# A change to a kernel

A Trainium2 kernel in raw Bass. Each change is traced through the code before it is run; then its result is given, and at the end why.

## The inputs

The reference program's inputs, by name, type and shape:

~~~text
x: float32 [4, 1024, 512]
itok_B_0_15: int32 [4]
itok_B_0_7: int32 [4]
condB_tauraws: float32 [4]
cond_256: float32 [4, 128]
condB_bn2: float32 [4]
cond_1024: float32 [4, 512]
L0_cond_fc1_w: float32 [2048, 512]
L0_cond_fc1_b: float32 [2048]
L0_cond_fc2_w: float32 [384, 2048]
L0_cond_fc2_b: float32 [384]
L0_cond_experts_w: float32 [16, 128, 2048]
L0_cond_experts_b: float32 [16, 128]
L1_cond_weight: float32 [8, 512, 512]
L1_cond_bias: float32 [8, 512]
L2_cond_tau_ctx: float32 []
L2_cond_Wg: float32 [512, 1024]
L2_cond_bg: float32 [512]
L2_cond_Wn1: float32 [128, 512]
L2_cond_bn1: float32 [128]
L2_cond_Wsoma: float32 [512, 512]
L2_cond_bsoma: float32 [512]
L2_cond_Wtemp: float32 [512, 512]
L2_cond_btemp: float32 [512]
L2_cond_Wout: float32 [512, 512]
L2_cond_gamma: float32 [512]
L2_cond_beta: float32 [512]
L3_cond_weight: float32 [16, 512, 512]
L3_cond_bias: float32 [16, 512]
~~~

## The kernel

This version passes the check below. Parts that the changes do not touch are left out, as marked.

~~~python
import numpy as np
import concourse.bass as bass
from concourse import mybir
from contextlib import ExitStack
F32 = mybir.dt.float32
F32R = mybir.dt.float32r
I32 = mybir.dt.int32
ALU = mybir.AluOpType
ACT = mybir.ActivationFunctionType
AX = mybir.AxisListType
P = 128
B, SEQ, DIM = 4, 1024, 512
HID, EXPERTS, SUBJECTS = 2048, 16, 8
TAUS = 4
TOK = 512
HALVES = SEQ // TOK
NT = B * HALVES
KC = DIM // P
HC = HID // P
SH = KC - 1
# ... lines 21 to 26 left out
        self.eng, self.seen = eng, {}
    def wait_ge(self, sem, value):
        if value > self.seen.get(sem.name, 0):
            self.seen[sem.name] = value
            self.eng.wait_ge(sem, value)
def build(nc, x, tok16, tok8, small, fc1_w, fc2_w, exp_w, exp_b, l1_w, l1_b, wg, wn1, wsoma, wtemp, wout,
          l3_w, l3_b, out):
    x2_dram = nc.dram_tensor("x2_dram", [NT, P, KC, TOK], F32, kind="Internal").ap()
    x2hl_dram = nc.dram_tensor("x2hl_dram", [NT, KC, P, 2, 1 + TOK], F32, kind="Internal").ap()
    mod_dram = nc.dram_tensor("mod_dram", [NT, TAUS, TOK], F32, kind="Internal").ap()
# ... lines 37 to 40 left out
    l3w_dram = nc.dram_tensor("l3w_dram", [B * KC, 2, P, DIM], F32, kind="Internal").ap()
    ctx = ExitStack()
    with ctx:
# ... lines 44 to 52 left out
        def sem(name):
            return ctx.enter_context(nc.semaphore(name))
# ... lines 55 to 79 left out
        temporal = place("temporal", 160, [KC, TOK])
# ... lines 81 to 90 left out
        x3_lo = [place(f"x3_lo{s}", at, [KC, TOK], F32R) for s, at in enumerate(xt_at)]
# ... lines 92 to 101 left out
        idx = const("idx", 2 * B, I32)
# ... lines 103 to 106 left out
        exp_b_sb = const("exp_b_sb", B)
        l1_b_sb = const("l1_b_sb", B * KC)
        l3_b_sb = const("l3_b_sb", B * KC)
# ... lines 110 to 122 left out
        bank = [ctx.enter_context(nc.psum_tensor(f"bank{i}", [P, TOK], F32)) for i in range(8)]
        acc = bank[0:KC]
# ... lines 125 to 167 left out
        s_pe = {k: sem("s_pe_" + k) for k in
                ("L1", "N1", "SO", "MO", "WG", "TE", "OU", "SS", "L3")}
# ... lines 170 to 205 left out
        s_x3lo = sem("s_x3lo")
        s_y = sem("s_y")
        s_out = [sem(f"s_out{s}") for s in range(2)]
        UNITS = NT * HC
        LAST = NT - 1
        TAIL = HC * LAST
        CONST_UNIT = HC + 1
        L1_UNIT = 4
        X2_UNIT = L1_UNIT + KC + 1
        SPLIT_UNIT = HC - 3
        def fc1_no(j):
            return j if j < 2 else 2 * j - 2
        def fc2_no(j):
            return 2 * j + 3 if j < HC - 2 else HC + j
        EXP_AT = (5, 6, 9, 13)
        ROUND = 13 + 2 * KC
        FIRST = 2 * HC + KC
        def exp_no(b, q):
            return FIRST + ROUND * (b - 1) + EXP_AT[q // KC]
        def l1_no(b, c):
            if b == 0:
                return 2 * HC + c
            return FIRST + ROUND * b - KC + c - (2 if b == B - 1 else 0)
        PARKED = [("WG", 0), ("WG", 1), ("WG", 2), ("WG", 3), ("N1", 0), ("WG", 4), ("WG", 5), ("WG", 6), ("WG", 7),
                  ("SO", 0), ("SO", 1), ("SO", 2), ("SO", 3)]
        PARKED += [(k, c) for k in ("TE", "OU") for c in range(KC)] + [("L3", c) for c in range(B * KC)]
        PARKED_AT = {part: p for p, part in enumerate(PARKED)}
        MADE = [p for p, (k, _) in enumerate(PARKED) if k in ("WG", "OU", "L3")]
        PARKED_UNITS = (2, 3, 4, 5, 6, 13, 14, HC, HC + 1, HC + 2, HC + 4, HC + 5, HC + 6)
        def parked_no(p):
            b, k = divmod(p, 13)
            return FIRST + ROUND * b + k + 2 * (k >= 5) + (k >= 7) + (k >= 10)
        def parked_in_unit(t, j):
            b, odd = divmod(t + 1, HALVES)
            unit = j if odd == 0 else j + HC
            if 0 < t < LAST and unit in PARKED_UNITS:
                p = 13 * (b - 1) + PARKED_UNITS.index(unit)
                if p < len(PARKED):
                    return p
            return None
        NO_OF_PARKED = {parked_no(p): p for p in range(len(PARKED))}
        STAGED = l1_no(B - 1, KC - 1) + 1
        def parked_dram(p):
            k, c = PARKED[p]
            return dict(WG=wg_dram, N1=wn1_dram, SO=wsoma_dram, TE=wtemp_dram, OU=wout_dram, L3=l3w_dram)[k][c]
        def stage_of(n):
            return stage_early[n] if n < EARLY else stage[n % 2]
        twofold = {fc2_no(j) for j in range(HC)}
        s_loaded, n_loaded = {}, {}
        at_slot = [0, 0]
        for n in range(STAGED):
            size = 32 if n in twofold else 16
            if n < EARLY:
                s_loaded[n], n_loaded[n] = s_early[n], size
            else:
                at_slot[n % 2] += size
                s_loaded[n], n_loaded[n] = s_st[n % 2], at_slot[n % 2]
        def blocks(st, a, z):
            return st[:, :].rearrange("p (c n) -> p c n", n=P)[:, a:z, :]
        def fc1_bank(u):
            return bank[KC + u % 2]
        def l1_bank(t, m):
            return bank[(6, 7, 6, 7 if t < LAST - 1 else 6)[m] if t < LAST else m]
        def l1_unit(t, m):
            return L1_UNIT + m + (t == LAST - 1 and m == KC - 1)
        def x2_unit(t):
            return X2_UNIT + (t == LAST - 1)
        def n1_bank(i):
            return bank[5 if i > 1 else 7]
        def mo_bank(i):
            return bank[5 if i > 1 else 7]
        def wg_bank(i, m):
            return bank[((4, 5, 6, 7) if i else (7, 6, 7, 6))[m]]
        def te_bank(m):
            return bank[m]
        def so_bank(m):
# ... lines 282 to 287 stand in the diff
            return ts_hi if i < LAST else spikes_hi_late
        def x2_at(i, c):
            return (KC * i + c) % SLOTS
        def use_no(i, c):
            return (KC * i + c) // SLOTS + 1
        def o_of_tile(i):
            return o_sb if i < LAST - 1 else o_late if i < LAST else temporal
        def x3_hi_of_tile(i):
            return x3_hi if i < LAST - 1 else x3_hi_late if i < LAST else ts_hi
        def l3w_of_tile(i, c):
            return l3w_hl[c] if i < LAST - 1 else l3w_last[c]
        def mo_split_no(i):
            return max(0, i - 2)
        def ss_split_no(i):
            return min(i, LAST - 1 - 1)
        last_squares = (sumsq, drive[0], drive[1], gated)
        def square_of(i, m):
            if i == LAST:
                return last_squares[m][:, :]
            return te_bank(m)[:, :] if i < LAST - 1 else sq_late[:, m, :]
        def rows_stored(i):
            return (s_mst_first, 16 * (i + 1)) if i < 2 else (s_mst, 16 * (i - 1))
        def rows_loaded(i, h):
            return (s_mld_first[h], 16 * (i + 1)) if i < 2 else (s_mld[h], 16 * (i - 1))
        def tracel_no(i, c, d):
            return TAUS * KC * (i // HALVES) + TAUS * c + d + 1
        block = ctx.enter_context(nc.Block())
        @block.sync
        def _(eng):
            on = Once(eng)
            def load_fc1(j):
                n = fc1_no(j)
                if n >= EARLY + 2:
                    on.wait_ge(s_stlo, n - 1)
                eng.dma_start(blocks(stage_of(n), 0, KC), fc1_w[j]).then_inc(s_loaded[n], 16)
            load_fc1(0)
            for c in range(KC):
                eng.dma_start(x_raw[0][:, c, :], x[0, :, c, :]).then_inc(s_x0[c], 16)
            load_fc1(1)
            load_fc1(2)
            on.wait_ge(s_idx, 32)
            expert = [nc.sync.value_load(idx[0:1, b:b + 1], min_val=0, max_val=EXPERTS - 1) for b in range(B)]
            subject = [nc.sync.value_load(idx[0:1, B + b:B + b + 1], min_val=0, max_val=SUBJECTS - 1)
                       for b in range(B)]
            def load_fc2(j):
                n = fc2_no(j)
                if n >= EARLY + 2:
                    on.wait_ge(s_stlo, n - 1)
                eng.dma_start(blocks(stage_of(n), 0, SH), fc2_w[j]).then_inc(s_loaded[n], 16)
                eng.dma_start(blocks(stage_of(n), SH, KC),
                              exp_w[bass.ds(expert[0], 1), :, j:j + 1, :].rearrange("e p a n -> p (e a) n")
                              ).then_inc(s_loaded[n], 16)
            def store_parked(p):
                n = parked_no(p)
                on.wait_ge(s_sthi, n + 1)
                on.wait_ge(s_psthi, 16 * p)
                eng.dma_start(parked_dram(p)[0], stage_hi[:, :].bitcast(F32)).then_inc(s_psthi, 16)
                on.wait_ge(s_stlo, n + 1)
                eng.dma_start(parked_dram(p)[1], stage_lo[n % 2][:, :].bitcast(F32)).then_inc(s_pstlo, 16)
            def staging_free(n):
                if n - 2 in NO_OF_PARKED:
                    p = NO_OF_PARKED[n - 2]
                    store_parked(p)
                    on.wait_ge(s_pstlo, 16 * (p + 1))
                else:
                    on.wait_ge(s_stlo, n - 1)
            def load_exp(b, q):
                n = exp_no(b, q)
                staging_free(n)
                eng.dma_start(blocks(stage_of(n), 0, KC),
                              exp_w[bass.ds(expert[b], 1), :, q:q + KC, :].rearrange("e p a n -> p (e a) n")
# ... lines 359 to 365 left out
            def load_parked(p):
                n, (k, c) = parked_no(p), PARKED[p]
                if k == "L3":
# ... lines 369 to 397 left out
            def load_wout(c):
                on.wait_ge(s_pe["L1"], KC * NT)
# ... lines 400 to 408 left out
            def load_xt(i):
# ... lines 410 to 413 left out
                elif i == 2:
                    on.wait_ge(s_x2lo, KC * NT)
                else:
                    on.wait_ge(s_pe["L3"], KC * (i - 2))
                on.wait_ge(s_x2st, 16 * (NT if i >= 2 else i + 1))
                eng.dma_start(xt[i % 3][:, :, :], x2_dram[i]).then_inc(s_xt[i % 3], 16)
            def load_slot(i, c):
# ... lines 421 to 433 left out
                if i % HALVES:
                    on.wait_ge(s_halo[c], 16 * (i // HALVES + 1))
                else:
                    on.wait_ge(s_zero, 16 * KC * B)
                s = x2_at(i, c)
                eng.dma_start(x2_slot[s][:, :, LEAD - 1:].bitcast(F32), x2hl_dram[i, c]).then_inc(s_slot[s], 16)
            def load_l3w(b):
                for c in range(KC):
                    if b == B - 1:
                        on.wait_ge(s_pe["WG"], KC * LAST + 1 + c // 2)
                    elif b:
                        on.wait_ge(s_pe["L3"], KC * HALVES * b)
# ... lines 446 to 448 left out
                    elif c == 2:
                        on.wait_ge(s_pstlo, 16 * len(PARKED))
                        on.wait_ge(s_stlo, STAGED)
                    else:
                        on.wait_ge(s_fc2, UNITS)
                    eng.dma_start(l3w_of_tile(HALVES * b, c)[:, :, :].bitcast(F32), parked("L3", KC * b + c)).then_inc(s_l3w[c], 16)
            load_fc2(0)
            for j in range(3, HC):
                load_fc1(j)
                load_fc2(j - 2)
                if j == 8:
                    load_x(1)
            load_fc2(HC - 2)
            load_fc2(HC - 1)
            for c in range(KC):
                load_l1(0, c)
            for b in range(1, B):
                p = 13 * (b - 1)
                load_parked(p)
                if b > 1:
                    load_x(2 * b - 1)
                for k in range(1, 5):
                    load_parked(p + k)
                load_exp(b, 0)
                load_exp(b, KC)
                store_x2(2 * b - 2)
                load_parked(p + 5)
                load_x(2 * b)
                load_parked(p + 6)
                load_exp(b, 2 * KC)
                for k in range(7, 10):
                    load_parked(p + k)
                load_exp(b, 3 * KC)
                for k in range(10, 13):
                    if p + k < len(PARKED):
                        load_parked(p + k)
                for c in range(KC):
                    load_l1(b, c)
                    if c == 2:
                        store_x2(2 * b - 1)
            load_x(LAST)
            load_wn1()
            for c in range(KC):
                load_slot(0, c)
            load_wg(0)
            load_xt(0)
            store_x2(LAST - 1)
            for m in range(1, KC):
                load_wg(m)
            for c in range(KC):
                load_wsoma(c)
            for c in range(KC):
                load_wtemp(c)
            for c in range(KC):
                load_slot(1, c)
            load_xt(1)
            for c in range(KC):
                load_wout(c)
            store_x2(LAST)
            for c in range(KC):
                on.wait_ge(s_x2lo, KC * LAST + c + 1)
                eng.dma_start(x2hl_dram[LAST, c, :, :, 1:1 + TOK], x_hl[LAST % 2][:, :, c, :].bitcast(F32)
                              ).then_inc(s_hl7[c], 16)
            load_xt(2)
            load_l3w(0)
            for r in range(1, NT + 2):
                if r + 1 < NT:
                    load_slot(r + 1, 0)
                    load_slot(r + 1, 1)
                if r >= 2:
                    i = r - 2
# ... lines 520 to 525 stand in the diff
                    if i + 3 < NT:
                        load_xt(i + 3)
                    if i % HALVES and i < LAST - 2:
                        load_l3w((i + 1) // HALVES)
# ... lines 530 to 537 stand in the diff
                on.wait_ge(s_hlst[c], 16 * LAST)
                on.wait_ge(s_halo[c], 16 * B)
        @block.gpsimd
        def _(eng):
            on = Once(eng)
            eng.dma_start(idx[0:1, 0:B], tok16).then_inc(s_idx, 16)
            eng.dma_start(idx[0:1, B:2 * B], tok8).then_inc(s_idx, 16)
            eng.dma_start(small_sb[:, :], small).then_inc(s_small, 16)
            eng.memset(zeros[:, :], 0.0).then_inc(s_id, 1)
            eng.memset(ident[:, :], 0.0).then_inc(s_id, 1)
            on.wait_ge(s_id, 2)
            eng.affine_select(out=ident[:, :], in_=ident[:, :], compare_op=ALU.not_equal, fill=1.0, base=0,
                              pattern=[[-1, P]], channel_multiplier=1).then_inc(s_id, 1)
            on.wait_ge(s_idx, 32)
            expert = [nc.gpsimd.value_load(idx[0:1, b:b + 1], min_val=0, max_val=EXPERTS - 1) for b in range(B)]
            subject = [nc.gpsimd.value_load(idx[0:1, B + b:B + b + 1], min_val=0, max_val=SUBJECTS - 1)
                       for b in range(B)]
            for b in range(B):
                eng.dma_start(exp_b_sb[:, b:b + 1], exp_b[bass.ds(expert[b], 1), :].rearrange("e p -> p e")
                              ).then_inc(s_pick, 16)
                eng.dma_start(l1_b_sb[:, b * KC:(b + 1) * KC],
                              l1_b[bass.ds(subject[b], 1), :, :].rearrange("e p c -> p (e c)")
                              ).then_inc(s_pick, 16)
                eng.dma_start(l3_b_sb[:, b * KC:(b + 1) * KC],
                              l3_b[bass.ds(expert[b], 1), :, :].rearrange("e p c -> p (e c)")
                              ).then_inc(s_pick, 16)
            def store_halo_zero(t):
                for c in range(KC):
                    eng.dma_start(x2hl_dram[t, c, :, :, 0:1], zeros[:, :].rearrange("p (a n) -> p a n", n=1),
                                  allow_slow_non_contiguous=True).then_inc(s_zero, 16)
            def store_hl(t, c):
                on.wait_ge(s_x2lo, KC * t + c + 1)
                eng.dma_start(x2hl_dram[t, c, :, :, 1:1 + TOK], x_hl[t % 2][:, :, c, :].bitcast(F32)
                              ).then_inc(s_hlst[c], 16)
                if t % HALVES == 0:
                    eng.dma_start(x2hl_dram[t + 1, c, :, :, 0:1], x_hl[t % 2][:, :, c, TOK - 1:TOK].bitcast(F32),
                                  allow_slow_non_contiguous=True).then_inc(s_halo[c], 16)
            def modulation(i):
                on.wait_ge(s_mod, i + 1)
                eng.tensor_scalar(mod_row[0:TAUS, :], mod_row[0:TAUS, :], 2.0, None, ALU.add).then_inc(s_mod2, 1)
                on.wait_ge(s_mod2, i + 1)
                eng.dma_start(mod_dram[i], mod_row[0:TAUS, :]).then_inc(s_mst_first, 16)
                on.wait_ge(*rows_stored(i))
                if i:
                    on.wait_ge(s_drive, KC * TAUS * i)
                else:
                    on.wait_ge(s_fc2, TAIL + 6)
                for h in range(2):
                    eng.dma_start(mod_t[:, 2 * h:2 * h + 2, :],
                                  mod_dram[i:i + 1, 2 * h:2 * h + 2, :].to_broadcast([P, 2, TOK])
                                  ).then_inc(s_mld_first[h], 16)
            def last_columns(i):
                for c in range(KC):
                    for d in range(TAUS):
                        on.wait_ge(s_trace, TAUS * (KC * i + c) + d + 1)
                        traced = drive[d % 2][:, :] if d else temporal[:, c, :]
                        eng.tensor_copy(trace_last[:, TAUS * c + d:TAUS * c + d + 1], traced[:, TOK - 1:TOK]
                                        ).then_inc(s_tracel, 1)
            for t in range(0, NT, HALVES):
                store_halo_zero(t)
            for t in range(1, NT):
                for j in range(HC):
                    if t == LAST and j == x2_unit(LAST - 1):
                        modulation(0)
                    if x2_unit(t - 1) <= j < x2_unit(t - 1) + 2:
                        store_hl(t - 1, 2 * (j - x2_unit(t - 1)))
                        store_hl(t - 1, 2 * (j - x2_unit(t - 1)) + 1)
            for i in range(NT):
                if i % HALVES == 0:
                    last_columns(i)
                if i == 0:
# ... lines 609 to 613 left out
        def _(eng):
# ... lines 615 to 624 left out
            def exp_hi(b, q):
                n = exp_no(b, q)
                on.wait_ge(s_fc2, HC * (HALVES * b - 1) + q + KC)
                copy_hi(n, wa[:, q:q + KC, 0, NB - 1, :], blocks(stage_of(n), 0, KC))
            def l1_hi(b, c):
                n = l1_no(b, c)
                if b:
                    on.wait_ge(s_pe["L1"], KC * HALVES * b)
# ... lines 633 to 643 left out
            def x_hi(t, c):
# ... lines 645 to 648 left out
                if t >= 2:
                    on.wait_ge(s_hlst[c], 16 * (t - 1))
                    if t % HALVES == 0:
                        on.wait_ge(s_halo[c], 16 * (t // HALVES))
# ... lines 653 to 661 left out
            def h1_of(i):
# ... lines 663 to 665 left out
                if i > 2:
                    on.wait_ge(s_out[1], 16 * HALVES * (i - 2))
                eng.activation(h1[:, :], n1_bank(i)[:, :], ACT.Gelu, bias=bn1_sb[:, 0:1]).then_inc(s_h1, 1)
# ... lines 669 to 672 left out
            def mod_of(i):
                on.wait_ge(s_pe["MO"], i + 1)
                eng.activation(mod_row[0:TAUS, :], mo_bank(i)[0:TAUS, :], ACT.Tanh, bias=bn2_sb[0:TAUS, 0:1],
                               scale=0.5).then_inc(s_mod, 1)
            def modulation(i):
                on.wait_ge(s_mod, i + 1)
                eng.activation(mod_row[0:TAUS, :], mod_row[0:TAUS, :], ACT.Identity, bias=two_sb[0:TAUS, 0:1]
# ... lines 680 to 688 left out
            def wg_tanh(i, m):
                ps = wg_bank(i, m)
                on.wait_ge(s_g, KC * i + m + 1)
                if i % HALVES == 0:
                    eng.activation(g_last[:, m:m + 1], ps[:, TOK - 1:TOK], ACT.Copy).then_inc(s_glast, 1)
                    on.wait_ge(s_glast, KC * (i // HALVES) + m + 1)
                eng.activation(ps[:, :], ps[:, :], ACT.Tanh, bias=bg_sb[:, m:m + 1], scale=0.5
                               ).then_inc(s_wgt, 1)
            def temporal_hi(i, m):
# ... lines 698 to 705 left out
                eng.activation(ts_hi[:, m, :], temporal[:, m, :], ACT.Copy).then_inc(s_temphi, 1)
            def te_tanh(i, m):
                on.wait_ge(s_pe["TE"], KC * i + m + 1)
                ps = te_bank(m)
                eng.activation(ps[:, :], ps[:, :], ACT.Tanh, bias=btemp_sb[:, m:m + 1], scale=0.5
                               ).then_inc(s_gate, 1)
            def spikes_hi(i, m):
# ... lines 713 to 715 left out
                else:
                    on.wait_ge(s_pe["SO"], KC * NT)
                eng.activation(spikes_hi_of_tile(i)[:, m, :], soma[:, m, :], ACT.Copy).then_inc(s_spkhi, 1)
            def soma_of(i, m):
# ... lines 720 to 722 left out
                else:
                    for c in range(KC):
                        on.wait_ge(s_hlst[c], 16 * LAST)
                        on.wait_ge(s_halo[c], 16 * B)
                eng.activation(soma[:, m, :], so_bank(m)[:, :], ACT.Gelu, bias=bsoma_sb[:, m:m + 1]
                               ).then_inc(s_soma, 1)
            def o_of(i, m):
                ps = te_bank(m)
                on.wait_ge(s_pe["OU"], KC * i + m + 1)
                if 0 < i < LAST - 1:
                    on.wait_ge(s_pe["L3"], KC * i)
# ... lines 734 to 738 left out
                if i == LAST:
                    if m == 0:
                        on.wait_ge(s_pe["SS"], LAST)
                    on.wait_ge(s_add, SH * KC * NT)
# ... lines 743 to 747 left out
                if m == 0:
                    if i:
                        on.wait_ge(s_pe["SS"], i)
                        on.wait_ge(s_pe["MO"], min(i + 2, NT))
                    eng.activation(sumsq[:, :], ps[:, :], ACT.Square).then_inc(s_sq, 1)
                else:
                    if i == LAST - 1:
                        on.wait_ge(s_pe["WG"], KC * NT)
# ... lines 756 to 759 left out
            def rows_std(i):
# ... lines 761 to 766 left out
                eng.activation(rstd[:, :], ss_bank(i)[:, :], ACT.Sqrt, bias=eps_sb[:, 0:1],
                               scale=1.0 / DIM).then_inc(s_std, 1)
            def x3_hi_of(i, m):
                on.wait_ge(s_x3, KC * i + m + 1)
                if i == LAST:
                    on.wait_ge(s_pe["OU"], KC * NT)
                eng.activation(x3_hi_of_tile(i)[:, m, :], xt[i % 3][:, m, :], ACT.Copy).then_inc(s_x3hi, 1)
            def y_of(i, m):
                b = i // HALVES
                on.wait_ge(s_pe["L3"], KC * i + m + 1)
                if i < LAST:
                    on.wait_ge(s_out[m % 2], 16 * (HALVES * i + m // 2))
                    on.wait_ge(*rows_stored(min(i + 2, LAST)))
                to = y_sb[m % 2][:, :] if i < LAST else temporal[:, m, :]
                eng.activation(to, l3_bank(i, m)[:, :], ACT.Identity, bias=l3_b_sb[:, b * KC + m:b * KC + m + 1]
                               ).then_inc(s_y, 1)
# ... lines 783 to 790 left out
            for u in range(UNITS):
# ... lines 792 to 796 left out
                eng.activation(ps[:, :], ps[:, :], ACT.Gelu, bias=fc1_b_sb[:, j:j + 1]).then_inc(s_gelu, 1)
# ... lines 798 to 811 left out
                b, half = divmod(t, HALVES)
                if half and b + 1 < B and j in (7, 11, 15):
                    exp_hi(b + 1, j - 7)
                if half == 0 and 0 < b < B:
# ... lines 816 to 833 left out
                if j in (SPLIT_UNIT, SPLIT_UNIT + 1) and t + 1 < NT:
# ... lines 835 to 858 left out
            on.wait_ge(s_wn2, 1)
            eng.activation(wn2_hl[:, 0, 0:TAUS], wn2_sb, ACT.Copy).then_inc(s_wn2, 1)
            soma_of(1, 0)
            soma_of(1, 1)
            for m in range(SH):
                temporal_hi(1, m)
            rows_std(0)
            soma_of(1, 2)
            soma_of(1, 3)
            for r in range(2, NT):
                if r == 2:
                    h1_of(r)
                    temporal_hi(r - 1, 3)
                else:
                    temporal_hi(r - 1, 3)
                    h1_of(r)
                    h1_hi_of(r)
                mod_of(r)
                modulation(r)
                wg_tanh(r, 0)
                te_tanh(r - 1, 0)
                for m in range(KC):
                    x3_hi_of(r - 2, m)
                for m in range(1, KC):
                    te_tanh(r - 1, m)
                for m in range(KC):
                    spikes_hi(r - 1, m)
                wg_tanh(r, 1)
                y_of(r - 2, 0)
                y_of(r - 2, 1)
                if r < LAST:
                    y_of(r - 2, 2)
                    y_of(r - 2, 3)
                wg_tanh(r, 2)
                o_of(r - 1, 0)
                o_of(r - 1, 1)
                wg_tanh(r, 3)
                o_of(r - 1, 2)
                o_of(r - 1, 3)
                if r <= LAST - 1:
                    sumsq_hi(r - 1)
                soma_of(r, 0)
                soma_of(r, 1)
                for m in range(SH):
                    temporal_hi(r, m)
                if r < LAST:
                    rows_std(r - 1)
                soma_of(r, 2)
                soma_of(r, 3)
            temporal_hi(LAST, 3)
            y_of(LAST - 2, 2)
            te_tanh(LAST, 0)
            rows_std(LAST - 1)
            te_tanh(LAST, 1)
            spikes_hi(LAST, 0)
            te_tanh(LAST, 2)
            spikes_hi(LAST, 1)
            spikes_hi(LAST, 2)
            te_tanh(LAST, 3)
            spikes_hi(LAST, 3)
            y_of(LAST - 2, 3)
            for m in range(KC):
                x3_hi_of(LAST - 1, m)
            on.wait_ge(s_z, KC * LAST)
            eng.activation(rstd[:, 0:1], eps_sb[:, 0:1], ACT.Sqrt).then_inc(s_chain, 1)
            for m in range(KC):
                o_of(LAST, m)
            y_of(LAST - 1, 0)
            rows_std(LAST)
            y_of(LAST - 1, 1)
            y_of(LAST - 1, 2)
# ... lines 930 to 937 stand in the diff
            def split_product(ps, w_hi, w_lo, x_hi, x_lo, first, final):
                eng.matmul(ps, w_hi, x_hi, start=first, stop=False)
                eng.matmul(ps, w_hi, x_lo, start=False, stop=False)
                return eng.matmul(ps, w_lo, x_hi, start=False, stop=final)
            def fc1(u):
                t, j = divmod(u, HC)
                on.wait_ge(s_stlo, fc1_no(j) + 1)
                if u >= 2:
                    on.wait_ge(s_hlo, u - 1)
                ps = fc1_bank(u)
                for c in range(KC):
                    on.wait_ge(s_xlo, KC * t + c + 1)
                    mm = split_product(ps[:, :], wa[:, j, 0, c, :], wa[:, j, 1, c, :],
                                       x_hl[t % 2][:, 0, c, :], x_hl[t % 2][:, 1, c, :], c == 0, c == KC - 1)
                mm.then_inc(s_fc1, 1)
            def fc2(u):
                t, j = divmod(u, HC)
                b = t // HALVES
                on.wait_ge(s_hlo, u + 1)
                on.wait_ge(s_stlo, (exp_no(b, j // KC * KC) if b else fc2_no(j)) + 1)
                for m in range(KC):
                    if j == 0 and t:
                        on.wait_ge(s_x1, KC * (t - 1) + m + 1)
                    mm = split_product(acc[m][:, :], wa[:, j, 0, KC + m, :], wa[:, j, 1, KC + m, :],
                                       h_hl[u % 2][:, 0, :], h_hl[u % 2][:, 1, :], j == 0, j == HC - 1)
                mm.then_inc(s_fc2, 1)
            def l1(t, m):
                if t == LAST:
                    if m >= 2:
                        on.wait_ge(s_soma, m + 1)
                else:
                    if m >= 2:
                        on.wait_ge(s_x2, KC * t + m - (t < LAST - 1 or m == 2))
                    elif t:
                        on.wait_ge(s_x2, KC * (t - 1) + m + 3)
                on.wait_ge(s_stlo, l1_no(t // HALVES, KC - 1) + 1)
                on.wait_ge(s_x1lo, KC * (t + 1))
                ps = l1_bank(t, m)
                for c in range(KC):
                    mm = split_product(ps[:, :], l1_hl[:, c, 0, m * P:(m + 1) * P],
                                       l1_hl[:, c, 1, m * P:(m + 1) * P], x_hl[t % 2][:, 0, c, :],
                                       x_hl[t % 2][:, 1, c, :], c == 0, c == KC - 1)
                mm.then_inc(s_pe["L1"], 1)
            def slot(i, c):
                s = x2_at(i, c)
                on.wait_ge(s_slot[s], 16 * use_no(i, c))
                return x2_slot[s]
            def n1(i):
                if i > 1:
                    on.wait_ge(s_soma, KC * (i - 1) + 2)
                else:
                    on.wait_ge(s_x2, KC * (LAST - 1) + 2)
                    if i:
                        on.wait_ge(s_gated, 3)
                on.wait_ge(s_wn1, 16)
                for c in range(KC):
                    x2 = slot(i, c)
                    mm = split_product(n1_bank(i)[:, :], wn1_hl[:, 0, c, :], wn1_hl[:, 1, c, :],
                                       x2[:, 0, LEAD:], x2[:, 1, LEAD:], c == 0, c == KC - 1)
                mm.then_inc(s_pe["N1"], 1)
            def mo(i):
                if i > 2:
                    on.wait_ge(s_wn2, 3)
                    on.wait_ge(s_h1hi, mo_split_no(i))
                    on.wait_ge(s_h1lo, mo_split_no(i))
                    split_product(mo_bank(i)[:, :], wn2_hl[:, 0, :], wn2_hl[:, 1, :], h1_hi[:, :], h1_lo[:, :],
                                  True, True).then_inc(s_pe["MO"], 1)
                    return
                on.wait_ge(s_h1, i + 1)
                eng.matmul(mo_bank(i)[0:TAUS, :], wn2_sb, h1[:, :], start=True, stop=True
                           ).then_inc(s_pe["MO"], 1)
            def gate(i, m):
# ... lines 1010 to 1028 left out
                else:
                    if i >= 2:
                        on.wait_ge(s_y, KC * (i - 2) + (3 if i < LAST else 1))
# ... lines 1032 to 1036 left out
                for c in range(KC):
                    x2 = slot(i, c)
                    for k, before in ((2 * c, 0), (2 * c + 1, 1)):
                        at = LEAD - before
                        mm = split_product(wg_bank(i, m)[:, :], wg_hl[m][:, k, 0, :], wg_hl[m][:, k, 1, :],
# ... lines 1042 to 1046 left out
                mm.then_inc(s_pe["WG"], 1)
            def te(i, m):
# ... lines 1049 to 1055 left out
                for c in range(KC):
                    on.wait_ge(s_templo, KC * i + (c | 1) + 1)
                    mm = split_product(te_bank(m)[:, :], wtemp_hl[:, c, 0, m * P:(m + 1) * P],
                                       wtemp_hl[:, c, 1, m * P:(m + 1) * P], ts_hi[:, c, :],
                                       temporal_lo[:, c, :], c == 0, c == KC - 1)
                mm.then_inc(s_pe["TE"], 1)
            def ou(i, m):
                on.wait_ge(s_spk, KC * i + m + 1)
                on.wait_ge(s_wout, 16 * KC)
                for c in range(KC):
                    on.wait_ge(s_spklo, KC * i + (c | 1) + 1)
                    mm = split_product(te_bank(m)[:, :], wout_hl[:, c, 0, m * P:(m + 1) * P],
                                       wout_hl[:, c, 1, m * P:(m + 1) * P], spikes_hi_of_tile(i)[:, c, :],
                                       spikes_lo[:, c, :], c == 0, c == KC - 1)
                mm.then_inc(s_pe["OU"], 1)
            def so_part(i, m, c):
                x2 = slot(i, c)
                return split_product(so_bank(m)[:, :], wsoma_hl[:, c, 0, m * P:(m + 1) * P],
                                     wsoma_hl[:, c, 1, m * P:(m + 1) * P], x2[:, 0, LEAD:],
                                     x2[:, 1, LEAD:], c == 0, c == KC - 1)
            def so(i, m):
# ... lines 1077 to 1080 left out
                elif i >= 2:
                    on.wait_ge(s_y, KC * (i - 1) if i < LAST else KC * (i - 2) + 2)
# ... lines 1083 to 1085 left out
                for c in range(KC):
                    mm = so_part(i, m, c)
                mm.then_inc(s_pe["SO"], 1)
            def so_pair(i):
                if i == 0:
                    on.wait_ge(s_x1, KC * NT)
# ... lines 1092 to 1095 left out
                for c in range(KC):
                    for m in (2, 3):
                        mm = so_part(i, m, c)
                        if c == KC - 1:
                            mm.then_inc(s_pe["SO"], 1)
                    if c < 2:
                        mm.then_inc(s_x2free, 1)
# ... lines 1103 to 1117 left out
            def l3_part(i, m, c):
                return split_product(l3_bank(i, m)[:, :], l3w_of_tile(i, c)[:, 0, m * P:(m + 1) * P],
                                     l3w_of_tile(i, c)[:, 1, m * P:(m + 1) * P], x3_hi_of_tile(i)[:, c, :],
                                     x3_lo[i % 3][:, c, :], c == 0, c == KC - 1)
            def l3(i, m, chunks=range(KC)):
                if m == 0:
                    on.wait_ge(s_gated, KC * (i + 2))
                    if i == LAST - 1:
                        on.wait_ge(s_y, KC * i)
                elif i == LAST - 2 and m >= 2:
                    on.wait_ge(s_gated, KC * LAST + m + 1)
                elif m == 1:
                    if i + 2 < NT:
                        on.wait_ge(s_gated, KC * (i + 2) + 1)
                    else:
                        on.wait_ge(s_soma, KC * LAST + 1)
                else:
                    on.wait_ge(s_y, KC * i + m - 1)
                for c in range(KC):
                    on.wait_ge(s_l3w[c], 16 * (i // HALVES + 1))
                for c in chunks:
                    on.wait_ge(s_x3lo, KC * i + (c | 1) + 1)
                    mm = l3_part(i, m, c)
                if c == KC - 1:
                    mm.then_inc(s_pe["L3"], 1)
            on.wait_ge(s_cst, 1)
            for _ in range(12):
                eng.matmul(bank[7][:, 0:P], ones[:, :].bitcast(F32), ones[:, :].bitcast(F32), start=True, stop=True)
            for u in range(UNITS + 2):
                t, j = divmod(u, HC)
                if u < UNITS:
                    fc1(u)
                if u >= 2:
                    fc2(u - 2)
                for m in range(KC):
                    if 0 < t < NT and j == l1_unit(t - 1, m):
                        l1(t - 1, m)
                if t == LAST:
                    if j == 7:
                        n1(0)
                    if j == 8:
                        mo(0)
                    if j in (9, 11, 13, 15):
                        gate(0, (j - 9) // 2)
            so(0, 0)
            so(0, 1)
            so_pair(0)
            l1(LAST, 0)
            l1(LAST, 1)
            n1(1)
            l1(LAST, 2)
            mo(1)
            gate(1, 0)
            l1(LAST, 3)
            for r in range(1, NT):
                if r > 1:
                    n1(r)
                    gate(r, 0)
                for m in range(KC):
                    te(r - 1, m)
                gate(r, 1)
                gate(r, 2)
                if r > 1:
                    for m in range(KC if r < LAST else 2):
                        l3(r - 2, m)
                gate(r, 3)
                for m in range(KC):
                    ou(r - 1, m)
                so(r, 0)
                so(r, 1)
                if r < LAST:
                    ss(r - 1)
                so_pair(r)
            l3(LAST - 2, 2)
            l3(LAST - 2, 3, range(2))
            te(LAST, 0)
            ss(LAST - 1)
            for m in range(1, KC):
                te(LAST, m)
            l3(LAST - 2, 3, range(2, KC))
            for m in range(KC):
                ou(LAST, m)
            l3(LAST - 1, 0)
            ss(LAST)
# ... lines 1202 to 1213 stand in the diff
            def low_part(lo, raw, hi):
                return eng.tensor_tensor(lo, raw, hi.bitcast(F32), ALU.subtract)
            def copy_lo(n, lo, src, hi):
                on.wait_ge(s_sthi, n + 1)
                low_part(lo, src, hi).then_inc(s_stlo, 1)
            def fc1_lo(j):
                n = fc1_no(j)
                copy_lo(n, wa[:, j, 1, 0:KC, :], blocks(stage_of(n), 0, KC), wa[:, j, 0, 0:KC, :])
            def fc2_lo(j):
                n = fc2_no(j)
                copy_lo(n, wa[:, j, 1, KC:NB, :], blocks(stage_of(n), 0, KC), wa[:, j, 0, KC:NB, :])
            def exp_lo(b, q):
                n = exp_no(b, q)
                copy_lo(n, wa[:, q:q + KC, 1, NB - 1, :], blocks(stage_of(n), 0, KC),
                        wa[:, q:q + KC, 0, NB - 1, :])
            def l1w_lo(b, c):
                n = l1_no(b, c)
                copy_lo(n, l1_hl[:, c, 1, :], stage_of(n)[:, :], l1_hl[:, c, 0, :])
            def parked_made(p):
                n, (k, c) = parked_no(p), PARKED[p]
                st = stage_of(n)
                if k in ("WG", "OU", "L3"):
                    on.wait_ge(s_loaded[n], n_loaded[n])
                if k == "WG" and c % 2 == 0:
                    on.wait_ge(s_loaded[n + 1], n_loaded[n + 1])
                    eng.tensor_tensor(st[:, :], stage_of(n + 1)[:, :], st[:, :], ALU.add).then_inc(s_made, 1)
                elif k == "WG":
                    on.wait_ge(s_made, MADE.index(p))
                    eng.tensor_scalar(st[:, :], st[:, :], alpha_minus[:, 0:1], None, ALU.mult).then_inc(s_made, 1)
                elif k == "OU":
                    eng.tensor_reduce(wout_mean[:, :], st[:, :], AX.X, ALU.add).then_inc(s_cen, 1)
                    on.wait_ge(s_cen, 2 * c + 1)
                    eng.tensor_scalar(wout_mean[:, :], wout_mean[:, :], 1.0 / DIM, None, ALU.mult).then_inc(s_cen, 1)
                    on.wait_ge(s_cen, 2 * c + 2)
                    eng.tensor_scalar(st[:, :], st[:, :], wout_mean[:, 0:1], 0.5, ALU.subtract, ALU.mult
                                      ).then_inc(s_made, 1)
                elif k == "L3":
                    on.wait_ge(s_id, 3)
                    square = st[:, c % KC * P:(c % KC + 1) * P]
                    eng.tensor_tensor(square, square, ident[:, :], ALU.add).then_inc(s_made, 1)
            def parked_lo(p):
                n = parked_no(p)
                if p in MADE:
                    on.wait_ge(s_made, MADE.index(p) + 1)
                copy_lo(n, stage_lo[n % 2][:, :], stage_of(n)[:, :], stage_hi[:, :])
            def x_lo(t, c):
                on.wait_ge(s_xhi, KC * t + c + 1)
                low_part(x_hl[t % 2][:, 1, c, :], x_raw[t % 2][:, c, :], x_hl[t % 2][:, 0, c, :]
                         ).then_inc(s_xlo, 1)
            def x1_lo(t, c):
                on.wait_ge(s_x1hi, KC * t + c + 1)
                low_part(x_hl[t % 2][:, 1, c, :], x_raw[t % 2][:, c, :], x_hl[t % 2][:, 0, c, :]
                         ).then_inc(s_x1lo, 1)
            def x2_lo(t, c):
                on.wait_ge(s_x2hi, KC * t + c + 1)
                low_part(x_hl[t % 2][:, 1, c, :], x_raw[t % 2][:, c, :], x_hl[t % 2][:, 0, c, :]
                         ).then_inc(s_x2lo, 1)
            def x1_of(t, m):
                on.wait_ge(s_fc2, HC * (t + 1))
                bias = fc2_b_sb[:, m:m + 1] if m < SH else exp_b_sb[:, t // HALVES:t // HALVES + 1]
                xr = x_raw[t % 2][:, m, :]
                eng.scalar_tensor_tensor(xr, acc[m][:, :], bias, xr, ALU.add, ALU.add).then_inc(s_x1, 1)
            def x2_of(t, m):
                on.wait_ge(s_pe["L1"], KC * t + m + 1)
                b = t // HALVES
                xr = x_raw[t % 2][:, m, :]
                eng.scalar_tensor_tensor(xr, l1_bank(t, m)[:, :], l1_b_sb[:, b * KC + m:b * KC + m + 1], xr,
                                         ALU.add, ALU.add).then_inc(s_x2, 1)
            def constants():
                on.wait_ge(s_small, 16)
# ... lines 1284 to 1307 left out
            def scan_g(i, m):
# ... lines 1309 to 1311 left out
                if i % HALVES:
                    on.wait_ge(s_glast, KC * (i // HALVES) + m + 1)
# ... lines 1314 to 1323 left out
            def drive_of(i, c, d):
# ... lines 1325 to 1333 left out
                if before >= 0 and e and tile % HALVES == 0:
# ... lines 1335 to 1337 left out
            def trace_of(i, c, d):
# ... lines 1339 to 1341 left out
                if i % HALVES:
# ... lines 1343 to 1348 left out
                traced = drive[d % 2][:, :] if d else temporal[:, c, :]
                eng.tensor_tensor_scan(traced, alpha[:, 1 + d:2 + d].to_broadcast([P, TOK]),
                                       drive[d % 2][:, :], start, ALU.mult, ALU.add).then_inc(s_trace, 1)
            def add_of(i, c, d):
# ... lines 1353 to 1356 left out
                elif i % HALVES == 0:
                    on.wait_ge(s_tracel, tracel_no(i, c, 0))
                eng.tensor_tensor(temporal[:, c, :], drive[d % 2][:, :], temporal[:, c, :], ALU.add
# ... lines 1360 to 1376 left out
            def temporal_low(i, p):
                on.wait_ge(s_temphi, KC * i + p + 2)
                low_part(temporal_lo[:, p:p + 2, :], temporal[:, p:p + 2, :], ts_hi[:, p:p + 2, :]
# ... lines 1380 to 1415 left out
            def x3_low(i, p, n):
                on.wait_ge(s_x3hi, KC * i + p + n)
                low_part(x3_lo[i % 3][:, p:p + n, :], xt[i % 3][:, p:p + n, :],
                         x3_hi_of_tile(i)[:, p:p + n, :]
                         ).then_inc(s_x3lo, n)
# ... lines 1421 to 1428 left out
            for u in range(UNITS):
# ... lines 1430 to 1434 left out
                if u == HC + 1:
                    on.wait_ge(s_pick, 16 * 3 * B)
# ... lines 1437 to 1452 left out
                b, half = divmod(t, HALVES)
                if half and b + 1 < B and j in (7, 11, 15):
                    exp_lo(b + 1, j - 7)
                if half == 0 and 0 < b < B:
# ... lines 1457 to 1489 left out
                if j in (SPLIT_UNIT, SPLIT_UNIT + 1) and t + 1 < NT:
# ... lines 1491 to 1541 left out
            for r in range(2, NT):
# ... lines 1543 to 1609 left out
def kernel(x, itok_B_0_15, itok_B_0_7, condB_tauraws, cond_256, condB_bn2, cond_1024, L0_cond_fc1_w,
# ... lines 1611 to 1637 left out
    data = {
        "x": a(x).reshape(B, HALVES, TOK, KC, P).transpose(0, 1, 4, 3, 2).reshape(NT, P, KC, TOK),
        "tok16": a(itok_B_0_15).reshape(1, B),
        "tok8": a(itok_B_0_7).reshape(1, B),
# ... lines 1642 to 1661 left out
    args.append(nc.dram_tensor("out", [NT, P, KC, TOK], F32, kind="ExternalOutput").ap())
# ... lines 1663 to 1665 left out
    return y.reshape(B, HALVES, P, KC, TOK).transpose(0, 1, 4, 3, 2).reshape(B, SEQ, DIM)
~~~

## The check

Each version is built for the chip and then run in the instruction-level simulator with its race detector on. The run must end, and the outputs must be finite and agree with the reference within bounds. A version can fail by a data race, a semaphore race, a deadlock, NaN or inf, wrong values, a read of memory that it has not written, or a refusal by the build. The simulator fills memory that was never written with NaN and refuses most reads of bytes that still belong to an earlier tile.

## Change 1, to the kernel above

~~~diff
--- before.py
+++ after.py
@@ -282,6 +282,8 @@
             return bank[(4, 5, 2, 3)[m]]
         def l3_bank(i, m):
             return bank[((7, 4, 6, 7) if i == LAST - 2 else (7, 4, 7, 4) if i < LAST else (1, 2, 3, 5))[m]]
+        HALF = [slice(h * TOK // 2, (h + 1) * TOK // 2) for h in range(2)]
+        half_bank = (bank[5], bank[6])
         def ss_bank(i):
             return bank[5 if i == LAST - 1 else 0]
         def spikes_hi_of_tile(i):
@@ -520,6 +522,8 @@
                     if r == LAST:
                         load_l3w(B - 1)
                     for m in range(KC):
+                        if i == LAST and m == KC - 1:
+                            break
                         on.wait_ge(s_y, KC * i + m + 1)
                         source = y_sb[m % 2][:, :] if i < LAST else temporal[:, m, :]
                         eng.dma_start(out[i, :, m, :], source).then_inc(s_out[m % 2], 16)
@@ -530,8 +534,11 @@
                 if r + 1 < NT:
                     load_slot(r + 1, 2)
                     load_slot(r + 1, 3)
-            for s in range(2):
-                on.wait_ge(s_out[s], 16 * HALVES * NT)
+            for h in range(2):
+                on.wait_ge(s_y, KC * NT + h)
+                eng.dma_start(out[LAST, :, KC - 1, HALF[h]], temporal[:, KC - 1, HALF[h]]).then_inc(s_out[1], 16)
+            on.wait_ge(s_out[0], 16 * HALVES * NT)
+            on.wait_ge(s_out[1], 16 * (HALVES * NT + 1))
             on.wait_ge(s_x2st, 16 * NT)
             for c in range(KC):
                 on.wait_ge(s_hl7[c], 16)
@@ -930,8 +937,12 @@
             for m in range(KC):
                 x3_hi_of(LAST, m)
             y_of(LAST - 1, 3)
-            for m in range(KC):
+            for m in range(KC - 1):
                 y_of(LAST, m)
+            for h in range(2):
+                on.wait_ge(s_pe["L3"], KC * NT + h)
+                eng.activation(temporal[:, KC - 1, HALF[h]], half_bank[h][:, HALF[h]], ACT.Identity,
+                               bias=l3_b_sb[:, B * KC - 1:B * KC]).then_inc(s_y, 1)
         @block.tensor
         def _(eng):
             on = Once(eng)
@@ -1202,12 +1213,25 @@
             for m in range(1, KC):
                 l3(LAST - 1, m)
             on.wait_ge(s_soma, KC * LAST + 2)
-            for c in range(KC):
+            def l3_half(h, c):
+                w = l3w_of_tile(LAST, c)[:, :, (KC - 1) * P:]
+                return split_product(half_bank[h][:, HALF[h]], w[:, 0, :], w[:, 1, :],
+                                     x3_hi_of_tile(LAST)[:, c, HALF[h]], x3_lo[LAST % 3][:, c, HALF[h]],
+                                     c == 0, c == KC - 1)
+            for c in range(2):
                 on.wait_ge(s_x3lo, KC * LAST + c + 1)
-                for m in range(KC):
-                    mm = l3_part(LAST, m, c)
-                    if c == KC - 1:
-                        mm.then_inc(s_pe["L3"], 1)
+                for m in range(KC - 1):
+                    l3_part(LAST, m, c)
+                for h in range(2):
+                    l3_half(h, c)
+            for m in range(KC - 1):
+                on.wait_ge(s_x3lo, KC * LAST + 3)
+                l3_part(LAST, m, 2)
+                on.wait_ge(s_x3lo, KC * LAST + 4)
+                l3_part(LAST, m, 3).then_inc(s_pe["L3"], 1)
+            for h in range(2):
+                l3_half(h, 2)
+                l3_half(h, 3).then_inc(s_pe["L3"], 1)
         @block.vector
         def _(eng):
             on = Once(eng)
~~~

### Trace

1. Hunks in order.
 - Helpers: `HALF` gives slices 0:256 and 256:512, and `half_bank` is banks 5 and 6.
 - Sync, tile loop: `break` at `i == LAST and m == KC - 1`, which drops one store on `s_out[1]`.
 - Sync, tail: two half-row stores after `s_y` waits, and a new final count on `s_out[1]`.
 - Scalar: `y_of(LAST, m)` for m = 0..2, then two half activations from banks 5 and 6 into `temporal`, incrementing `s_y`.
 - Tensor: last-tile L3 reordered. Columns m = 0..2 use `l3_part`. Column 3 uses `l3_half`. Increments go to `s_pe["L3"]`.

2. Constants: NT = 8, LAST = 7, KC = 4, TOK = 512, HALVES = 2. `slice(h * TOK // 2, (h + 1) * TOK // 2)` gives 0:256 for h = 0 and 256:512 for h = 1. Together they cover the 512 columns once, with no overlap.

3. Does the early `break` lose more than the intended store? For i = 7 (r = 9) the loop issues m = 0, 1, 2 and leaves only the m loop. The statements after it are `if i + 3 < NT`, `load_l3w` under `i < LAST - 2`, and the slot loads under `r + 1 < NT`; none applies at r = 9. The missing chunk `out[7, :, 3, :]` is written by the two tail stores, at columns 0:256 and 256:512. Every output byte has one writer.

4. Do the `s_out` totals match? `s_out[0]` receives m = 0 and 2 for 8 tiles, so 16 stores and 256; the wait is 16 * 2 * 8 = 256. `s_out[1]` receives m = 1 and 3 for tiles 0..6 (14 stores), m = 1 of tile 7, and two halves: 17 stores, 272. The wait is 16 * (16 + 1) = 272. The only wait that follows the tail stores asks for the full total, so mixed partial completions cannot satisfy it early. Earlier waits in `y_of` are limited to `i < LAST` and reach at most 16 * (12 + 1) = 208, which is tile 6's m = 1 store; `y_of(6, 3)` must finish before any later `s_out[1]` store is issued. That wait is not disturbed.

5. `s_pe["L3"]` counts. After tile 6 it stands at 28. The new loop increments at c = 3 for m = 0, 1, 2, giving 29, 30, 31, and the halves give 32 and 33. Scalar waits: `y_of(LAST, m)` uses KC*7 + m + 1 = 29, 30, 31. The halves use `KC * NT + h` = 32, 33. Each wait names the increment attached to the last matmul of its own bank. The Trainium skill's TensorE page says matmuls start and complete in program order, so a count also covers the earlier matmuls.

6. `s_y` counts. It is 28 after `y_of(6, 3)`, then 29..31 after the three full chunks, and 32 and 33 after the halves. Sync waits `KC * NT + h`, again 32 and 33, before reading `temporal[:, 3, HALF[h]]`. The half 0 store can run while the scalar engine writes half 1, but the bytes are 0:256 against 256:512 of the chunk.

7. Bank 6 is new for tile 7. Which accesses came before? `wg_bank(7, 2)` is bank 6, then `l3_bank(5, 2)` is bank 6 as well, from the tuple (7, 4, 6, 7). `l3(5, 2)` waits `s_gated >= KC * LAST + m + 1` = 31, which orders the gate's use of the bank ahead. The remaining reader is `y_of(LAST - 2, 2)` on the scalar engine, whose increment makes `s_y` 23. Can `l3_half(1, 0)` overwrite it? The tensor queue runs `l3(LAST - 1, 0)` first, and that executes `on.wait_ge(s_y, KC * i)` with i = 6, so 24. Both `y_of(5, 2)` and `y_of(5, 3)` have then finished. Tile 6 uses (7, 4, 7, 4), never 6. `ss_bank(LAST)` is 0, and squares of tile 7 go to `sumsq`, `drive` and `gated`. The printed maps leave bank 6 idle.

8. Bank 5: does `l3_half(0, 0)` meet soma or the row statistic? `so_bank(1)` is 5, closed by `on.wait_ge(s_soma, KC * LAST + 2)`, which stays in place. `ss_bank(6)` is 5 too, read by `rows_std(LAST - 1)`. The first last-tile matmul waits `s_x3lo >= 29`, and `x3_low` waits `s_x3hi`, produced by `x3_hi_of(7, 0)` on the scalar queue after `rows_std(LAST - 1)`. The reader is finished.

9. Accumulation groups: h = 0 starts at c = 0 in bank 5 and h = 1 starts at c = 0 in bank 6. Could a start clear a neighbour's written bits? The skill's PSUM page gives the zero region as one 2 KiB bank by the quadrants written. Banks 1, 2, 3, 5, 6 each hold one group, so interleaving five groups at c = 0 and 1 clears none. Each half sees c = 0, 1, 2, 3, with `final` at c = 3. In bank 5 only columns 0:256 are written and read, in bank 6 only 256:512.

10. Operand readiness. At c = 0, 1 the wait is KC*7 + c + 1. Chunk 2 waits 31 and chunk 3 waits 32, both before m = 0's last parts. `Once` drops the repeats for m = 1, 2, whose values are already seen. The halves at c = 2, 3 come later on the same queue. `x3_low` adds n after its whole slice is written, so counts 31 and 32 cover those chunks however it is grouped. Weights come from `l3w_last`, awaited at 64 by `l3(6, ...)`.

11. Operands: `l3w_of_tile(LAST, c)[:, :, 384:]` leaves 128 columns, and `w[:, 0, :]` and `w[:, 1, :]` are the hi and lo parts. These match the m = 3 slice 384:512. Moving operands are 256 wide and outputs 256 fp32, 1 KiB inside one bank. Bias `B * KC - 1:B * KC` is column 15, equal to b*KC + m = 12 + 3. The activations read PSUM and write SBUF in fp32.

12. Does writing `temporal` destroy data still needed? `o_of_tile(LAST)` is `temporal`. `y_of(7, 0)` waits L3 = 29, whose matmul follows `s_x3lo` = 32, and that follows all four x3 chunks. The first increment still comes after the last low part.

13. Bank conflicts and hang. While the scalar engine reads bank 1, 2 or 3, the tensor engine is in a later bank. While it reads bank 5, the tensor engine can only be in bank 6. Scalar reads of tile 6 are in 7 and 4. Tensor waits need `s_x3lo` only, and the `x3_hi_of(LAST, m)` that its vector producers wait for precede `y_of(LAST, 0)` in scalar order, so no cycle forms. Sync's waits on 32 and 33 follow finite scalar work.

14. Weighing: no fault was found. The riskiest new access is the write of bank 6 columns 256:512 by `l3_half(1, 0)`, closed by `on.wait_ge(s_y, KC * i)` in `l3(LAST - 1, 0)` with value 24. The increment and store totals agree at 33, 33 and 272. Some last-tile vector lines are left out, so a small doubt stays there. The expected result is a pass.

Verdict before the run: it passes the check (chance of passing: 92 in 100).

### Result

The version passed the check. It also gave the right result on a Trainium2 chip.

## Why change 1 passed

A near version failed with a data race:

~~~text
PsumBankConflict: PSUM bank conflict (core 0): Activation READ(bank5) and the earlier PE WRITE(bank5) both use PSUM bank 5, partitions 0-31, and nothing orders them: the earlier instruction is PE instruction #5902 and engine Activation is only synchronized with PE instructions through #5899.
Prior Instruction I-9818 :  PE Matmult out=[dt.float32@bank5_set+256:[[512, 128], [1, 256]]] in=[dt.float32r@ts_hi_96_set+1792:[[2048, 128], [1, 256]], dt.float32r@l3w_last3_113_set+896:[[1024, 128], [1, 128]]] start_tensor_calc=False stop_tensor_calc=True tile_size=(128, 128) tile_position=(0, 0)  update:S[s_pe_L3]++1
[cut]
~~~

From that version to this one (the hunks that bear on the fault; one other is left out):

~~~diff
--- before.py
+++ after.py
@@ -283,4 +283,6 @@
         def l3_bank(i, m):
             return bank[((7, 4, 6, 7) if i == LAST - 2 else (7, 4, 7, 4) if i < LAST else (1, 2, 3, 5))[m]]
+        HALF = [slice(h * TOK // 2, (h + 1) * TOK // 2) for h in range(2)]
+        half_bank = (bank[5], bank[6])
         def ss_bank(i):
             return bank[5 if i == LAST - 1 else 0]
@@ -940,7 +941,6 @@
                 y_of(LAST, m)
             for h in range(2):
-                half = slice(h * TOK // 2, (h + 1) * TOK // 2)
                 on.wait_ge(s_pe["L3"], KC * NT + h)
-                eng.activation(temporal[:, KC - 1, half], l3_bank(LAST, KC - 1)[:, half], ACT.Identity,
+                eng.activation(temporal[:, KC - 1, HALF[h]], half_bank[h][:, HALF[h]], ACT.Identity,
                                bias=l3_b_sb[:, B * KC - 1:B * KC]).then_inc(s_y, 1)
         @block.tensor
@@ -1214,20 +1214,23 @@
                 l3(LAST - 1, m)
             on.wait_ge(s_soma, KC * LAST + 2)
+            def l3_half(h, c):
+                w = l3w_of_tile(LAST, c)[:, :, (KC - 1) * P:]
+                return split_product(half_bank[h][:, HALF[h]], w[:, 0, :], w[:, 1, :],
+                                     x3_hi_of_tile(LAST)[:, c, HALF[h]], x3_lo[LAST % 3][:, c, HALF[h]],
+                                     c == 0, c == KC - 1)
             for c in range(2):
                 on.wait_ge(s_x3lo, KC * LAST + c + 1)
-                for m in range(KC):
+                for m in range(KC - 1):
                     l3_part(LAST, m, c)
-            for m in range(KC):
+                for h in range(2):
+                    l3_half(h, c)
+            for m in range(KC - 1):
                 on.wait_ge(s_x3lo, KC * LAST + 3)
                 l3_part(LAST, m, 2)
                 on.wait_ge(s_x3lo, KC * LAST + 4)
-                if m < KC - 1:
-                    l3_part(LAST, m, 3).then_inc(s_pe["L3"], 1)
+                l3_part(LAST, m, 3).then_inc(s_pe["L3"], 1)
             for h in range(2):
-                half = slice(h * TOK // 2, (h + 1) * TOK // 2)
-                w = l3w_of_tile(LAST, KC - 1)[:, :, (KC - 1) * P:]
-                split_product(l3_bank(LAST, KC - 1)[:, half], w[:, 0, :], w[:, 1, :],
-                              x3_hi_of_tile(LAST)[:, KC - 1, half], x3_lo[LAST % 3][:, KC - 1, half],
-                              False, h == 1).then_inc(s_pe["L3"], 1)
+                l3_half(h, 2)
+                l3_half(h, 3).then_inc(s_pe["L3"], 1)
         @block.vector
         def _(eng):
~~~

The easiest place to break is the tail, where the scalar engine empties one half while the tensor engine computes the other. In this version `half_bank = (bank[5], bank[6])` puts the halves in different banks. The wait `on.wait_ge(s_pe["L3"], KC * NT + h)` gives 32 for half 0. After that increment only `l3_half(1, 2)` and `l3_half(1, 3)` remain, and both write bank 6 while Activation reads bank 5.

The near version kept both halves in `l3_bank(LAST, KC - 1)`, which is bank 5. Its message names a PE write at `bank5_set+256`, 256 columns wide, instruction #5902, with Activation synchronized only through #5899. The difference of 3 is one `split_product`, the second half's. The reader is likely the half 0 activation, since the message prints no operand for it. Disjoint columns did not help: the message reports the conflict for bank 5, partitions 0-31. The Trainium skill's PSUM page agrees that two engines on one bank and quadrant collide even at other addresses, and that the hardware does not arbitrate. The near version on a chip: not run.

Bank 6 is free by then. `l3(LAST - 1, 0)` waits `s_y` at 24, past `y_of(LAST - 2, 2)`, which makes it 23.

The trace in hindsight. Step 13 decided it: Activation can read bank 5 only while the tensor engine is in bank 6, which is the risk the near version's run shows. Step 14 ranked the reuse of bank 6 as riskiest instead; step 7 closes that with 24 against 23. Recounted: `s_pe["L3"]` ends at 33, `s_y` at 33, and `s_out[1]` takes 14 + 1 + 2 = 17 stores, 272. Steps 8, 10 and 12 lean partly on vector or scalar lines left out, such as the body of `rows_std` and the x3 chain; the pass settles those doubts for the simulator, and the correct chip result supports them.

To carry over. When a PSUM result is split so that one engine drains a part while TensorE still writes the rest, check that the parts lie in different banks or different quadrants, not merely different columns. Then check that the last reader of the newly used bank is waited for.
